# A change to a kernel

A Trainium2 kernel in raw Bass. Each change is traced through the code before it is run; then its result is given, and at the end why.

## The kernel

This version passes the check below. Parts that the changes do not touch are left out, as marked.

~~~python
import concourse.bass as bass
from concourse import mybir
from contextlib import ExitStack
def gat_stack(nc, x, adj_t, w0, w0_t, a0, w_out, b_out, w1_t, w1, r1, w2, w2_t, av2, w3, w3_t, av3, out):
    fp32, bf16, i32 = mybir.dt.float32, mybir.dt.bfloat16, mybir.dt.int32
    ALU, ACT, AX = mybir.AluOpType, mybir.ActivationFunctionType, mybir.AxisListType
    N, D = x.shape
    H = w0.shape[0]
    P = 128
    NT = N // P
    CH = N // 2
    NK = CH // P
    VW = D + 1
    RING = 8
    PER_BANK = 512 // VW
    NB = -(-NK // PER_BANK)
    STAGE = 5
    OUT_AT, DEN_AT = 10, 7
    Q = 32
# ... lines 20 to 27 stand in the diff
    ctx = ExitStack()
    with ctx:
        def sb(name, shape, dt=fp32):
            return ctx.enter_context(nc.sbuf_tensor(name, shape, dt))
        def sem(name):
            return ctx.enter_context(nc.semaphore(name))
        adjT = sb("adjT", [P, NT, N], bf16)
        stage = sb("stage", [P, STAGE, CH], i32)
        probs = sb("probs", [P, RING, CH])
        rho = sb("rho", [P, N])
        rho_rows = sb("rho_rows", [H, N])
        V = sb("V", [P, NT, VW])
        X = sb("X", [P, NT, D])
        hT = sb("hT", [P, N])
        rows = sb("rows", [P, 2, NK, D])
        xn = sb("xn", [P, NK, D])
        fill = sb("fill", [P, NK, D])
# ... lines 45 to 50 stand in the diff
        a0_sb = sb("a0_sb", [P, H, 2])
        aL_sb = sb("aL_sb", [P, 3, 2])
        wa0 = sb("wa0", [P, 2, H])
# ... lines 54 to 58 left out
        ident = sb("ident", [P, P])
        stats = sb("stats", [P, NT, 6])
        mv = sb("mv", [P, NT, 2])
        nwt = sb("nwt", [P, 4, NT])
        seed = sb("seed", [P, NT], i32)
        hsum = sb("hsum", [P, 4])
        hmean = sb("hmean", [P, 2])
        cmax = sb("cmax", [P, H])
        s2_col = sb("s2_col", [P, NT])
        c_row = sb("c_row", [H, 1])
        c_rep = sb("c_rep", [P, H])
        d_all = sb("d_all", [P, H, NT])
        t_all = sb("t_all", [P, H, NT])
        v_all = sb("v_all", [P, H, NT])
        t_now = sb("t_now", [P, NT])
        v_now = sb("v_now", [P, NT])
        den = sb("den", [P, 4, NK])
        empty = sb("empty", [P, 2, NK])
        rho_dram = nc.dram_tensor("rho_dram", (H, N), fp32, kind="Internal").ap()
        acc = ctx.enter_context(nc.psum_tensor("acc", [P, 2, NB, 512], fp32))
# ... lines 79 to 94 stand in the diff
        wa_ready = sem("wa_ready")
        dve_step = sem("dve_step")
# ... lines 97 to 99 left out
        rstd_ready = sem("rstd_ready")
        norm_dve = sem("norm_dve")
        norm_act = sem("norm_act")
        hT_psum = sem("hT_psum")
        hT_ready = sem("hT_ready")
        s2_psum = sem("s2_psum")
        cmax_ready = sem("cmax_ready")
        cmaxT_psum = sem("cmaxT_psum")
        c_row_ready = sem("c_row_ready")
        c_psum = sem("c_psum")
        d_ready = sem("d_ready")
        tv_ready = sem("tv_ready")
        s1_psum = sem("s1_psum")
        r_ready = sem("r_ready")
        rho_ready = sem("rho_ready")
# ... lines 115 to 120 left out
        wh_psum = sem("wh_psum")
        wh_copied = sem("wh_copied")
        s1_copied = sem("s1_copied")
        v_ready = sem("v_ready")
        probs_ready = sem("probs_ready")
# ... lines 126 to 128 left out
        rows_ready = sem("rows_ready")
# ... lines 130 to 137 left out
        block = ctx.enter_context(nc.Block())
        x_v = x.rearrange("(t p) d -> p t d", p=P)
# ... lines 140 to 152 stand in the diff
                c, j = n // NT, n % NT
                if n >= STAGE:
                    sp.wait_ge(adj_ready, n - STAGE + 1)
                sp.dma_start(stage[:, n % STAGE, :], adj_t[j * P:(j + 1) * P, c * CH:(c + 1) * CH]).then_inc(adj_in[n % STAGE], 16)
            sp.wait_ge(x_written, 10)
            sp.dma_start(out_v[:, 0:NK, :], X[:, 0:NK, :]).then_inc(out_done, 16)
            sp.wait_ge(x_written, 12)
            sp.dma_start(out_v[:, NK:NT, :], X[:, NK:NT, :]).then_inc(out_done, 16)
            sp.wait_ge(out_done, 32)
        @block.gpsimd
        def _(pool):
            nc.gpsimd.memset(ident[:, :], 0.0).then_inc(ident_zero, 1)
# ... lines 165 to 170 stand in the diff
                pool.dma_start(WLt[:, l, :], w).then_inc(w_in, 16)
            for l, a in enumerate((r1, av2, av3)):
                pool.dma_start(aL_sb[:, l, :], a).then_inc(w_in, 16)
            pool.dma_start(bias_rep[:, :], b_out.rearrange("(o d) -> o d", o=1).to_broadcast([P, D])).then_inc(w_in, 16)
            pool.dma_start(Wout[:, :, :], w_out.rearrange("(h d) o -> d h o", h=H)).then_inc(w_in, 16)
            def load_rho(h, c):
                pool.dma_start(rho[:, c * CH:(c + 1) * CH],
                               rho_dram[bass.ds(h, 1), c * CH:(c + 1) * CH].to_broadcast([P, CH])).then_inc(rho_in[c], 16)
            for i, c in enumerate((1, 0)):
                pool.wait_ge(rho_ready, 2 * i + 4)
                pool.dma_start(rho_dram[:, c * CH:(c + 1) * CH], rho_rows[:, c * CH:(c + 1) * CH]).then_inc(rho_stored, 16)
# ... lines 182 to 184 left out
            with pool.Fori(0, H - 1) as h:
                for c in range(2):
                    pool.wait_ge(probs_ready, h * (2 * NT) + (c + 1) * NT)
                    load_rho(h + 1, c)
        @block.tensor
# ... lines 190 to 219 stand in the diff
                    last = nc.tensor.matmul(group(c, k), hT[:, at:at + P], w, start=True, stop=True)
                last.then_inc(s2_psum, 1)
            def s1(k, wa_s1, bank):
                nc.tensor.matmul(bank[0:wa_s1.shape[1], :], wa_s1, hT[:, k * 512:(k + 1) * 512],
                                 start=True, stop=True).then_inc(s1_psum, 1)
            def project(q, g, w, before=None):
                if g >= 2:
                    pe.wait_ge(v_ready, q * 4 + g - 1)
                elif before is not None:
                    pe.wait_ge(x_added, before + g)
                for k in range(4):
                    j = 4 * g + k
# ... lines 232 to 244 stand in the diff
                s1(0, wa_s1, side[:, 0, :])
                s1(1, wa_s1, side[:, 1, :])
            def keep_warm(count, where):
                for k in range(count):
                    nc.tensor.matmul(where, ident[:, :], ident[:, :], start=True, stop=True)
            def late_scores(n, wa_s1, w):
# ... lines 251 to 255 left out
                s1(3, wa_s1, side[:, 1, :])
            def rest_of_wh(q, w):
# ... lines 258 to 263 stand in the diff
                    last = nc.tensor.matmul(side[:, k, 0:cols], hmean[:, 1:2].to_broadcast([P, P]),
                                            w[:, k * cols:(k + 1) * cols], start=True, stop=True)
                last.then_inc(meanw_psum, 1)
            def unit(u, c, q, asides=(), later=None):
                if later is not None:
                    pe.wait_ge(wh_copied, 2 * later)
# ... lines 270 to 279 stand in the diff
                    last.then_inc(summed, 1)
                    for at, work in asides:
                        if at == j:
                            work()
# ... lines 284 to 289 left out
            def side_free(u, q):
                pe.wait_ge(x_added, 2 * u + 1)
                pe.wait_ge(v_ready, q * 4 + 4)
# ... lines 293 to 310 left out
            def later_vectors():
                pe.wait_ge(w_in, 11 * 16)
                pe.wait_ge(meanw_ready, 1)
                for l in range(3):
                    last = nc.tensor.matmul(side[:, 0, 2 * l:2 * l + 2], WLt[:, l, :], aL_sb[:, l, :], start=True, stop=True)
                last.then_inc(waL_psum, 1)
# ... lines 317 to 342 stand in the diff
                    (11, lambda: project(h + 1, 0, w, before=4 * h + 2)),
                    (12, lambda: project(h + 1, 1, w, before=4 * h + 2)),
# ... lines 345 to 348 left out
            wa1 = wa_now[:, 0:1].to_broadcast([P, P])
# ... lines 350 to 356 left out
            pe.wait_ge(wh_copied, 1)
# ... lines 358 to 362 left out
            with pe.Fori(0, 2) as l:
                w = head_of(WL, l + 1)
                early_scores(l + 2, wa1, w)
                pe.wait_ge(wh_copied, 2 * l + 3)
# ... lines 367 to 374 left out
        def _(act):
            def cast(n0, n1):
                for n in range(n0, n1):
                    c, j = n // NT, n % NT
# ... lines 379 to 406 stand in the diff
                v_out = v_all[:, :, :] if heads > 1 else v_now[:, :]
# ... lines 408 to 432 stand in the diff
                    m = min(PER_BANK, NK - b * PER_BANK)
                    last = nc.scalar.activation(V[:, c * NK + b * PER_BANK:c * NK + b * PER_BANK + m, :],
                                                acc[:, c, b, 0:m * VW].rearrange("p (k v) -> p k v", k=m), ACT.Copy)
                last.then_inc(wh_copied, 1)
            def copy_early(n):
                copy_wh(n, 0)
                for k in range(2):
                    act.wait_ge(s1_psum, n * 4 + k + 3)
                    nc.scalar.activation(rho[:, k * 512:(k + 1) * 512], side[:, k, :], ACT.Copy).then_inc(s1_copied, 1)
# ... lines 442 to 473 left out
            def copy_transposed(u):
                for b in range(2):
                    act.wait_ge(hpT_psum, b + 1)
                    nc.scalar.activation(hpT[:, 4 * b:4 * b + 4, :], side[:, b, :].rearrange("p (k i) -> p k i", k=4),
                                         ACT.Copy).then_inc(hpT_ready, 1)
            def finish(u, c):
                act.wait_ge(rden_ready, u + 1)
# ... lines 481 to 500 stand in the diff
            cast(24, 2 * NT)
            with act.Fori(0, H - 1) as h:
# ... lines 503 to 509 stand in the diff
            finish(2 * H - 2, 0)
            fill_rows(1)
# ... lines 512 to 515 left out
            def start_layer(n, tv):
                relu_transposed(n, 1)
                copy_wh(n, 1)
                factors(n, 1)
                rho_exp(n * 4 + 2, 0, 1)
                act.wait_ge(wh_copied, 2 * n)
# ... lines 522 to 534 stand in the diff
                nonlinear(2 * l + U2, ACT.Exp)
                fill_rows(1)
# ... lines 537 to 539 left out
        def _(dve):
            steps = [0]
            base = [0]
            def link(ins):
# ... lines 544 to 558 stand in the diff
                nc.vector.memset(nwt[:, 2, first:end], 0.0)
                for k in range(first, end):
                    last = nc.vector.bn_aggr(mv[:, k, :], stats[:, k, :])
                link(last)
                y, v, s, m = (nwt[:, i, first:end] for i in range(4))
                link(nc.vector.tensor_scalar(v, mv[:, first:end, 1], EPS, None, ALU.add))
                link(nc.vector.tensor_scalar(seed[:, first:end], v.bitcast(i32), -0.5, 1597463007.0, ALU.mult, ALU.add))
                g = seed[:, first:end].bitcast(fp32)
                for it in range(3):
                    link(nc.vector.scalar_tensor_tensor(s, g, -0.5, g, ALU.mult, ALU.mult))
                    link(nc.vector.tensor_tensor(s, s, v, ALU.mult))
# ... lines 570 to 623 stand in the diff
                    to = rho[:, k * 512:(k + 1) * 512]
# ... lines 625 to 628 left out
                    else:
# ... lines 630 to 641 stand in the diff
                        if at == j:
                            work()
            def denominators(u, c, guard=True, store=False):
                dve.wait_ge(summed, (u + 1) * NT)
# ... lines 646 to 652 left out
            def divide(u, c, f):
                for k in range(NK):
                    if f is not None:
                        if k % 4 == 0:
                            dve.wait_ge(fill_ready, 2 * f + k // 4 + 1)
                        ins = nc.vector.scalar_tensor_tensor(rows[:, 0, k, :], group(c, k)[:, 0:D], den[:, 3, k:k + 1],
                                                             fill[:, k, :], ALU.mult, ALU.add)
                    else:
                        ins = nc.vector.tensor_scalar(rows[:, 0, k, :], group(c, k)[:, 0:D], den[:, 3, k:k + 1], None, ALU.mult)
# ... lines 662 to 673 left out
            def add_projection(u, c):
                for b in range(2):
                    dve.wait_ge(proj_psum, 2 * u + b + 1)
                    at = X[:, c * NK + 4 * b:c * NK + 4 * b + 4, :]
# ... lines 678 to 683 left out
            def add_elu(u, c):
                at = [X[:, c * NK + 4 * b:c * NK + 4 * b + 4, :] for b in range(2)]
                for b in range(2):
                    dve.wait_ge(rows_ready, 2 * u + b + 2)
                    last = nc.vector.scalar_tensor_tensor(at[b], rows[:, 0, 4 * b:4 * b + 4, :], 0.0, at[b], ALU.max, ALU.add)
                link(last)
                for b in range(2):
                    dve.wait_ge(act_ready, 2 * u + b + 1)
                    nc.vector.scalar_tensor_tensor(at[b], rows[:, 1, 4 * b:4 * b + 4, :], 1.0, at[b],
                                                   ALU.min, ALU.add).then_inc(x_written, 1)
            def add_gelu(u, c):
                for b in range(2):
# ... lines 696 to 708 stand in the diff
                        dve.wait_ge(rho_in[1], (h + 1) * 16)
                    elif j == 0 and not isinstance(h, int):
                        dve.wait_ge(rho_in[0], h * 16)
                    if blocks:
                        dve.wait_ge(adj_ready, c * NT + j + 1)
                return before
            def add_bias():
                dve.wait_ge(w_in, 11 * 16)
                link(nc.vector.memset(waL[:, 3, :], 0.0))
# ... lines 718 to 724 stand in the diff
                base[0] = h * PER + outside
                unit(2 * h + 1, 1, rho_and_adj(h, 1, True), head0_asides(2 * h, 0))
                dve.wait_ge(probs_ready, (2 * h + 2) * NT)
# ... lines 728 to 733 left out
            dve.wait_ge(waL_ready, 1)
# ... lines 735 to 749 stand in the diff
            def next_attention_vectors(n, l):
                dve.wait_ge(s1_psum, n * 4 + 6)
                nc.vector.tensor_copy(wa_now[:, :], waL[:, bass.ds(l, 1), :].rearrange("p a s -> p (a s)")
                                      if not isinstance(l, int) else waL[:, l, :]).then_inc(wa_ready, 1)
# ... lines 754 to 760 stand in the diff
            PER = PER_LATE
            outside, steps[0] = steps[0], 0
# ... lines 763 to 772 stand in the diff
                                  (9, lambda: link(nc.vector.tensor_scalar(X[:, :, :], X[:, :, :], 1.0, None, ALU.subtract)))))
                dve.wait_ge(rho_ready, 4 * l + 14)
# ... lines 775 to 781 stand in the diff
                assert steps[0] == PER, steps[0]
# ... lines 783 to 808 left out
~~~

## The check

Each version is built for the chip and then run in the instruction-level simulator with its race detector on. The run must end, and the outputs must be finite and agree with the reference within bounds. A version can fail by a data race, a semaphore race, a deadlock, NaN or inf, wrong values, a read of memory that it has not written, or a refusal by the build. The simulator fills memory that was never written with NaN and refuses most reads of bytes that still belong to an earlier tile.

## Change 1, to the kernel above

~~~diff
--- before.py
+++ after.py
@@ -20,8 +20,9 @@
     PER_LATE = 36
     WARM = 20
     WARM_FIRST = 28
-    WARM_START = (20, 4)
-    FIRST_SPLIT = (5, 6)
+    WARM_START = (20, 2)
+    LOG_EXP = "natural_log_exp_and_others"
+    MW = D + H
     WARM_SHORT = 4
     ALPHA, EPS = 0.2, 1e-5
     U1, U2 = 2 * H, 2 * H + 2
@@ -45,6 +46,9 @@
         hpT = sb("hpT", [P, NK, P])
         W0 = sb("W0", [P, H, D])
         Wout = sb("Wout", [P, H, D])
+        W0s = sb("W0s", [P, MW])
+        s2_all = sb("s2_all", [P, NT, H])
+        eps_col = sb("eps_col", [P, 1])
         WL = sb("WL", [P, 3, VW])
         W0t = sb("W0t", [P, H, D])
         WLt = sb("WLt", [P, 3, D])
@@ -79,16 +83,31 @@
         side = ctx.enter_context(nc.psum_tensor("side", [P, 2, 512], fp32))
         score_bank = acc[:, 0, 2, :]
         CT, CC, CW = 260, 390, 480
+        FT, FC = 140, 270
         idle = score_bank[:, CT:CT + P]
-        idle_first = acc[:, 1, 2, 0:P]
-        s1_banks = [acc[:, 1, 0, :], acc[:, 1, 1, :]]
-        first_banks = [side[:, 0, :], side[:, 1, :], acc[:, 0, 0, :], acc[:, 0, 1, :]]
+        first_scores = acc[:, 1, 2, :]
+        idle_first = first_scores[:, 300:300 + P]
+        first_banks = [side[:, 0, :], side[:, 1, :], acc[:, 1, 0, :], acc[:, 1, 1, :]]
         first_xn = [xn, rows[:, 0, :, :]]
         x_in = [sem(f"x_in{c}") for c in range(2)]
         w0_in = sem("w0_in")
         w0t_in = sem("w0t_in")
         w_in = sem("w_in")
         adj_in = [sem(f"adj_in{s}") for s in range(STAGE)]
+        eps_ready = sem("eps_ready")
+        var_ready = sem("var_ready")
+        log_ready = sem("log_ready")
+        root_ready = sem("root_ready")
+        w0s_in = sem("w0s_in")
+        first_norm_dve = sem("first_norm_dve")
+        first_norm_act = sem("first_norm_act")
+        first_hT_dve = sem("first_hT_dve")
+        first_hT_act = sem("first_hT_act")
+        first_hT_psum = sem("first_hT_psum")
+        first_wh = sem("first_wh")
+        first_v = sem("first_v")
+        first_half = sem("first_half")
+        first_copied = sem("first_copied")
         ident_zero = sem("ident_zero")
         ident_ready = sem("ident_ready")
         adj_ready = sem("adj_ready")
@@ -140,13 +159,15 @@
         out_v = out.rearrange("(t p) d -> p t d", p=P)
         def group(c, k):
             return acc[:, c, k // PER_BANK, (k % PER_BANK) * VW:(k % PER_BANK) * VW + VW]
-        def first_norm(n):
-            return isinstance(n, int) and n == 0
+        def first_group(t):
+            b, g = t // PER_BANK, t % PER_BANK
+            return acc[:, b // NB, b % NB, g * MW:(g + 1) * MW]
         @block.sync
         def _(sp):
             for c in range(2):
                 sp.dma_start(X[:, c * NK:(c + 1) * NK, :], x_v[:, c * NK:(c + 1) * NK, :]).then_inc(x_in[c], 16)
             sp.dma_start(a0_sb[:, :, :], a0).then_inc(w0t_in, 16)
+            sp.dma_start(W0s[:, 0:D], w0[0, :, :]).then_inc(w0s_in, 16)
             sp.dma_start(W0t[:, :, :], w0_t.rearrange("h d f -> d h f")).then_inc(w0t_in, 16)
             sp.dma_start(W0[:, :, :], w0.rearrange("h f d -> f h d")).then_inc(w0_in, 16)
             for n in range(2 * NT):
@@ -165,6 +186,8 @@
             pool.wait_ge(ident_zero, 1)
             nc.gpsimd.affine_select(out=ident[:, :], in_=ident[:, :], compare_op=ALU.not_equal, fill=1.0,
                                     base=0, pattern=[[-1, P]], channel_multiplier=1).then_inc(ident_ready, 1)
+            nc.gpsimd.memset(eps_col[:, :], EPS).then_inc(eps_ready, 1)
+            pool.wait_ge(x_in[1], 16)
             for l, w in enumerate((w1_t, w2, w3)):
                 pool.dma_start(WL[:, l, 0:D], w).then_inc(w_in, 16)
             for l, w in enumerate((w1, w2_t, w3_t)):
@@ -190,30 +213,32 @@
         def _(pe):
             def transpose_normed(n, c):
                 for r in range(2 * c, 2 * c + 2):
-                    pe.wait_ge(norm_act if r % 2 else norm_dve, 2 * n + c + 1)
+                    pe.wait_ge(norm_act if r % 2 else norm_dve, 2 * (n - 1) + c + 1)
                     for k in range(4):
                         last = nc.tensor.transpose(side[:, r % 2, k * P:(k + 1) * P],
                                                    xn[:, (r % 2) * 4 + k, :], ident[:, :])
                     last.then_inc(hT_psum, 1)
                 if c == 1:
                     keep_warm(WARM_SHORT, idle)
-                pe.wait_ge(hT_ready, n * 4 + 2 * c + 2)
+                pe.wait_ge(hT_ready, (n - 1) * 4 + 2 * c + 2)
                 if c == 0:
                     pe.wait_ge(wa_ready, n + 1)
-            def transpose_first(c):
-                for r in range(2 * c, 2 * c + 2):
-                    pe.wait_ge(norm_dve, c + 1)
-                    if r % 2:
-                        pe.wait_ge(norm_act, c + 1)
-                    for k in range(4):
-                        last = nc.tensor.transpose(first_banks[r][:, k * P:(k + 1) * P],
-                                                   first_xn[c][:, (r % 2) * 4 + k, :], ident[:, :])
-                    last.then_inc(hT_psum, 1)
-            def s2_of_heads(c):
-                for j in range(c * NK, (c + 1) * NK):
-                    last = nc.tensor.matmul(score_bank[:, j * H:(j + 1) * H], hT[:, j * P:(j + 1) * P],
-                                            wa0[:, 1, :], start=True, stop=True)
-                last.then_inc(s2_psum, 1)
+            def transpose_first(r):
+                pe.wait_ge(first_norm_dve, r + 1)
+                pe.wait_ge(first_norm_act, r + 1)
+                for k in range(4):
+                    last = nc.tensor.transpose(first_banks[r][:, k * P:(k + 1) * P],
+                                               first_xn[r // 2][:, (r % 2) * 4 + k, :], ident[:, :])
+                last.then_inc(first_hT_psum, 1)
+            def first_wh_and_s2():
+                pe.wait_ge(wa_ready, 1)
+                pe.wait_ge(w0s_in, 16)
+                for t in range(NT):
+                    if t % 4 == 0:
+                        pe.wait_ge(first_hT_act if t % 8 else first_hT_dve, t // 8 + 1)
+                    last = nc.tensor.matmul(first_group(t), hT[:, t * P:(t + 1) * P], W0s[:, :], start=True, stop=True)
+                    if t % PER_BANK == PER_BANK - 1 or t == NT - 1:
+                        last.then_inc(first_wh, 1)
             def wh_and_s2(c, w):
                 for k in range(NK):
                     at = (c * NK + k) * P
@@ -232,13 +257,12 @@
                     last = nc.tensor.matmul(side[:, g % 2, k * D:(k + 1) * D], hT[:, j * P:(j + 1) * P], w,
                                             start=True, stop=True)
                 last.then_inc(wh_psum, 1)
-            def spread_max(n, heads, meanwhile=None):
+            def spread_max(n, heads):
+                bank, ct, cc = (first_scores, FT, FC) if heads > 1 else (score_bank, CT, CC)
                 pe.wait_ge(cmax_ready, n + 1)
-                nc.tensor.transpose(score_bank[0:heads, CT:CT + P], cmax[:, 0:heads], ident[:, :]).then_inc(cmaxT_psum, 1)
-                if meanwhile is not None:
-                    meanwhile()
+                nc.tensor.transpose(bank[0:heads, ct:ct + P], cmax[:, 0:heads], ident[:, :]).then_inc(cmaxT_psum, 1)
                 pe.wait_ge(c_row_ready, n + 1)
-                nc.tensor.matmul(score_bank[:, CC:CC + heads], c_row[0:heads, 0:1].to_broadcast([heads, P]),
+                nc.tensor.matmul(bank[:, cc:cc + heads], c_row[0:heads, 0:1].to_broadcast([heads, P]),
                                  ident[0:heads, 0:heads], start=True, stop=True).then_inc(c_psum, 1)
             def early_scores(n, wa_s1, w):
                 wh_and_s2(0, w)
@@ -258,6 +282,8 @@
                 return ((1, lambda: project(q, 2, w)), (3, lambda: project(q, 3, w)))
             def mean_rows(m, w, heads, sem_free, value):
                 pe.wait_ge(hmean_ready, m)
+                if heads > 1:
+                    pe.wait_ge(w0_in, 16)
                 pe.wait_ge(sem_free, value)
                 cols = min(512, heads * D)
                 for k in range(heads * D // cols):
@@ -270,10 +296,17 @@
                 for j in range(NT):
                     if j == 0 and not (isinstance(u, int) and u == 0):
                         pe.wait_ge(rows_ready, 2 * u - 1)
-                    if c == 0 and j % 4 == 0:
+                    first = j == 0 and isinstance(u, int) and u == 0
+                    if first:
+                        pe.wait_ge(first_v, 1)
+                        pe.wait_ge(first_half, 1)
+                    elif c == 0 and (j % 4 == 0 or isinstance(u, int) and u == 0 and j == 1):
                         pe.wait_ge(v_ready, q * 4 + j // 4 + 1)
-                    pe.wait_ge(probs_ready, u * NT + j + 1)
+                    if not first:
+                        pe.wait_ge(probs_ready, u * NT + j + 1)
                     for k in range(NK):
+                        if first and k == NK // 2:
+                            pe.wait_ge(probs_ready, 1)
                         last = nc.tensor.matmul(group(c, k), probs[:, j % RING, k * P:(k + 1) * P], V[:, j, :],
                                                 start=(j == 0 and k % PER_BANK == 0), stop=(j == NT - 1),
                                                 skip_group_check=True)
@@ -317,26 +350,21 @@
             keep_warm(WARM_START[1], idle_first)
             wa1 = wa0[:, 0, :]
             wa_head = wa0[:, 0, 0:1].to_broadcast([P, P])
-            for c in range(2):
-                transpose_first(c)
-            pe.wait_ge(wa_ready, 1)
-            for c in range(2):
-                pe.wait_ge(hT_ready, 2 * c + 2)
-                s2_of_heads(c)
-            spread_max(0, H, lambda: s1(0, wa_head, s1_banks[0]))
-            s1(1, wa_head, s1_banks[1])
-            pe.wait_ge(w0_in, 16)
-            project(0, 0, W0[:, 0, :])
-            project(0, 1, W0[:, 0, :])
+            keep_warm(WARM_START[1], idle_first)
+            for r in range(4):
+                transpose_first(r)
+            first_wh_and_s2()
+            s1(0, wa_head, side[:, 0, :])
+            spread_max(0, H)
+            s1(1, wa_head, side[:, 1, :])
             def rows_of_heads(c):
                 pe.wait_ge(r_ready, 4 - 2 * c)
                 for k in range(2):
-                    s1(2 * c + k, wa1, s1_banks[k])
-            unit(0, 0, 0, ((0, lambda: rows_of_heads(1)), (4, lambda: rows_of_heads(0))) + rest_of_wh(0, W0[:, 0, :]) + (
-                (7, lambda: mean_rows(1, W0[:, :, :].rearrange("p h d -> p (h d)"), H, v_ready, 4)),
-                (13, later_vectors)))
+                    s1(2 * c + k, wa1, side[:, k, :])
+            unit(0, 0, 0, ((1, lambda: rows_of_heads(1)), (5, lambda: rows_of_heads(0)),
+                           (9, lambda: mean_rows(1, W0[:, :, :].rearrange("p h d -> p (h d)"), H, r_ready, 6)),
+                           (14, later_vectors)))
             pe.wait_ge(waL_ready, 1)
-            pe.wait_ge(r_ready, 6)
             with pe.Fori(0, H - 1) as h:
                 w = head_of(W0, h + 1)
                 unit(2 * h + 1, 1, h, aside(2 * h, h, head_of(Wout, h)) + (
@@ -379,28 +407,47 @@
                     act.wait_ge(adj_in[n % STAGE], 16 * (n // STAGE + 1))
                     nc.scalar.activation(adjT[:, j, c * CH:(c + 1) * CH], stage[:, n % STAGE, :], ACT.Sign).then_inc(adj_ready, 1)
             def relu_transposed(n, c):
-                act.wait_ge(rstd_ready, n + 1 if first_norm(n) else 2 * n + c)
+                act.wait_ge(rstd_ready, 2 * n + c)
                 for k in range(4, NK):
                     at = c * NK + k
                     last = nc.scalar.activation(xn[:, k, :], X[:, at, :], ACT.Identity, bias=nwt[:, 3, at:at + 1],
                                                 scale=nwt[:, 0, at:at + 1])
                 last.then_inc(norm_act, 1)
                 for r in range(2 * c, 2 * c + 2):
-                    act.wait_ge(hT_psum, n * 4 + r + 1)
+                    act.wait_ge(hT_psum, (n - 1) * 4 + r + 1)
                     nc.scalar.activation(hT[:, r * 512:(r + 1) * 512], side[:, r % 2, :], ACT.Relu,
                                          accum_out=hsum[:, r:r + 1]).then_inc(hT_ready, 1)
-            def first_relu_transposed():
+            def first_inverse_root():
+                act.wait_ge(eps_ready, 1)
+                act.wait_ge(var_ready, 1)
+                nc.scalar.activation(nwt[:, 2, :], mv[:, :, 1], ACT.Ln, bias=eps_col[:, 0:1]).then_inc(log_ready, 1)
+                act.wait_ge(log_ready, 1)
+                nc.scalar.activation(nwt[:, 0, :], nwt[:, 2, :], ACT.Exp, scale=-0.5).then_inc(root_ready, 1)
+            def first_transposed():
                 act.wait_ge(rstd_ready, 1)
-                for c in range(2):
-                    for k in range(FIRST_SPLIT[c], NK):
-                        at = c * NK + k
-                        last = nc.scalar.activation(first_xn[c][:, k, :], X[:, at, :], ACT.Identity, bias=nwt[:, 3, at:at + 1],
-                                                    scale=nwt[:, 0, at:at + 1])
-                    last.then_inc(norm_act, 1)
                 for r in range(4):
-                    act.wait_ge(hT_psum, r + 1)
+                    for k in range(2, 4):
+                        at = 4 * r + k
+                        last = nc.scalar.activation(first_xn[r // 2][:, at % NK, :], X[:, at, :], ACT.Identity,
+                                                    bias=nwt[:, 3, at:at + 1], scale=nwt[:, 0, at:at + 1])
+                    last.then_inc(first_norm_act, 1)
+                for r in (1, 3):
+                    act.wait_ge(first_hT_psum, r + 1)
                     nc.scalar.activation(hT[:, r * 512:(r + 1) * 512], first_banks[r], ACT.Relu,
-                                         accum_out=hsum[:, r:r + 1]).then_inc(hT_ready, 1)
+                                         accum_out=hsum[:, r:r + 1]).then_inc(first_hT_act, 1)
+            def first_copy_wh(b):
+                act.wait_ge(first_wh, b + 1)
+                ins = nc.scalar.activation(V[:, PER_BANK * b:PER_BANK * (b + 1), 0:D],
+                                           acc[:, 0, b, 0:PER_BANK * MW].rearrange("p (g m) -> p g m", m=MW)[:, :, 0:D], ACT.Copy)
+                ins.then_inc(first_copied, 1)
+            def first_scale_v(g):
+                for t in range(4 * g, 4 * g + 4):
+                    where = V[:, t, 0:D] if t < NK + 1 else first_group(t)[:, 0:D]
+                    last = nc.scalar.activation(V[:, t, 0:D], where, ACT.Copy, scale=v_all[:, 0, t:t + 1])
+                    if t == 0:
+                        last.then_inc(first_v, 1)
+                        rho_exp(0, 0, 1, (1,))
+                last.then_inc(v_ready, 1)
             def factors(n, heads):
                 act.wait_ge(d_ready, n + 1)
                 t_out = t_all[:, :, :] if heads > 1 else t_now[:, :]
@@ -408,25 +455,23 @@
                 d_in = d_all[:, :, :] if heads > 1 else d_all[:, 0, :]
                 nc.scalar.activation(t_out, d_in, ACT.Exp, scale=1 - ALPHA).then_inc(tv_ready, 1)
                 nc.scalar.activation(v_out, d_in, ACT.Exp, scale=ALPHA).then_inc(tv_ready, 1)
-            def rho_exp(count, c, heads):
+            def rho_exp(count, c, heads, which=(0, 1)):
                 r_buf = rho_rows if heads > 1 else rho
-                for k in range(2 * c, 2 * c + 2):
+                for k in (2 * c + i for i in which):
                     act.wait_ge(r_ready, count + k % 2 + 1)
                     nc.scalar.activation(r_buf[:, k * 512:(k + 1) * 512], r_buf[:, k * 512:(k + 1) * 512], ACT.Exp,
                                          scale=-(1 - ALPHA)).then_inc(rho_ready, 1)
-            def scale_v(q, between=None):
+            def scale_v(q):
                 for g in range(4):
-                    act.wait_ge(wh_psum, q * 4 + g + 1)
+                    act.wait_ge(wh_psum, (q - 1) * 4 + g + 1)
                     nc.scalar.activation(V[:, 4 * g:4 * g + 4, D], v_now[:, 4 * g:4 * g + 4], ACT.Copy)
                     for k in range(4):
                         last = nc.scalar.activation(V[:, 4 * g + k, 0:D], side[:, g % 2, k * D:(k + 1) * D], ACT.Copy,
                                                     scale=v_now[:, 4 * g + k:4 * g + k + 1])
                     last.then_inc(v_ready, 1)
-                    if between is not None:
-                        between(g)
             def copy_wh(n, c):
                 if c == 0:
-                    act.wait_ge(s2_psum, 2 * n + 1)
+                    act.wait_ge(s2_psum, 2 * n - 1)
                 else:
                     act.wait_ge(cmax_ready, n + 1)
                 for b in range(NB):
@@ -481,20 +526,37 @@
                 fill_rows(c)
                 nonlinear(u, ACT.Exp)
                 move_blocks(u)
+            nc.scalar.preload_act_table_set(LOG_EXP)
             act.wait_ge(wa_psum, 1)
-            nc.scalar.activation(wa0[:, :, :], score_bank[:, CW:CW + 2 * H].rearrange("p (h s) -> p s h", s=2),
-                                 ACT.Copy).then_inc(wa_ready, 1)
-            first_relu_transposed()
-            cast(0, 4)
+            wa_scores = score_bank[:, CW:CW + 2 * H].rearrange("p (h s) -> p s h", s=2)
+            nc.scalar.activation(W0s[:, D:MW], wa_scores[:, 1, :], ACT.Copy)
+            nc.scalar.activation(wa0[:, :, :], wa_scores, ACT.Copy).then_inc(wa_ready, 1)
+            first_inverse_root()
+            first_transposed()
+            for b in range(NB):
+                cast(b, b + 1)
+                first_copy_wh(b)
+            cast(3, 4)
             factors(0, H)
-            rho_exp(0, 0, 1)
+            rho_exp(0, 0, 1, (0,))
             act.wait_ge(tv_ready, 2)
-            nc.scalar.activation(v_now[:, :], v_all[:, 0, :], ACT.Copy).then_inc(tv_ready, 1)
-            act.wait_ge(tv_ready, 3)
-            scale_v(0, lambda g: (cast(4 + 3 * g, 7 + 3 * g), g == 1 and rho_exp(2, 1, H), g == 2 and rho_exp(4, 0, H)))
+            nc.scalar.activation(V[:, :, D], v_all[:, 0, :], ACT.Copy)
+            act.wait_ge(first_copied, NB)
+            first_scale_v(0)
+            cast(4, 6)
+            first_scale_v(1)
+            cast(6, 9)
+            first_scale_v(2)
+            cast(9, 12)
+            first_scale_v(3)
+            cast(12, 15)
+            rho_exp(2, 1, H)
+            cast(15, 20)
+            rho_exp(4, 0, H)
+            cast(20, 23)
             copy_mean(1, H)
             take_mean(mean_w[:, 0:D], 1)
-            cast(16, 24)
+            cast(23, 24)
             act.wait_ge(waL_psum, 1)
             nc.scalar.activation(WL[:, 0:3, D], side[:, 0, 1:6:2], ACT.Copy)
             nc.scalar.activation(waL[:, 0:3, :], side[:, 0, 0:6].rearrange("p (l s) -> p l s", l=3), ACT.Copy).then_inc(waL_ready, 1)
@@ -503,7 +565,7 @@
                 finish(2 * h, 0)
                 nc.scalar.activation(v_now[:, :], v_all[:, bass.ds(h + 1, 1), :].rearrange("p a t -> p (a t)"),
                                      ACT.Copy).then_inc(tv_ready, 1)
-                act.wait_ge(tv_ready, h + 4)
+                act.wait_ge(tv_ready, h + 3)
                 scale_v(h + 1)
                 finish(2 * h + 1, 1)
                 take_mean(mean_w[:, bass.ds((h + 1) * D, D)], h + 2)
@@ -522,13 +584,13 @@
                 act.wait_ge(tv_ready, tv)
                 scale_v_later(n, range(4))
                 rho_exp(n * 4 + 4, 1, 1)
-            start_layer(1, H + 4)
+            start_layer(1, H + 3)
             nonlinear(U1, ACT.Gelu)
             relu_transposed(2, 0)
             nonlinear(U1 + 1, ACT.Gelu)
             with act.Fori(0, 2) as l:
                 copy_early(l + 2)
-                start_layer(l + 2, 2 * l + (H + 6))
+                start_layer(l + 2, 2 * l + (H + 5))
                 copy_mean(l + 2, 1)
                 take_mean(mean_w[:, 0:D], l + (H + 1))
                 fill_rows(0)
@@ -544,15 +606,55 @@
                 steps[0] += 1
                 ins.then_inc(dve_step, 1)
                 dve.wait_ge(dve_step, base[0] + steps[0])
-            def norm(n, halves, last_added=None):
-                first, end = halves[0] * NK, (halves[-1] + 1) * NK
+            def first_norm():
+                for c in range(2):
+                    dve.wait_ge(x_in[c], 16)
+                    for k in range(c * NK, (c + 1) * NK):
+                        last = nc.vector.bn_stats(stats[:, k, :], X[:, k, :])
+                    link(last)
+                    nc.vector.memset(nwt[:, 1, c * NK:(c + 1) * NK], 0.0)
+                    for k in range(c * NK, (c + 1) * NK):
+                        last = nc.vector.bn_aggr(mv[:, k, :], stats[:, k, :])
+                last.then_inc(var_ready, 1)
+                y, s, m = (nwt[:, i, :] for i in (0, 1, 3))
+                dve.wait_ge(root_ready, 1)
+                link(nc.vector.scalar_tensor_tensor(s, y, -0.5, y, ALU.mult, ALU.mult))
+                link(nc.vector.scalar_tensor_tensor(s, mv[:, :, 1], EPS, s, ALU.add, ALU.mult))
+                link(nc.vector.scalar_tensor_tensor(y, s, 1.5, y, ALU.add, ALU.mult))
+                nc.vector.scalar_tensor_tensor(m, mv[:, :, 0], -1.0, y, ALU.mult, ALU.mult).then_inc(rstd_ready, 1)
+                for r in range(4):
+                    for k in range(2):
+                        at = 4 * r + k
+                        ins = nc.vector.tensor_scalar(first_xn[r // 2][:, at % NK, :], X[:, at, :], mv[:, at, 0:1],
+                                                      nwt[:, 0, at:at + 1], ALU.subtract, ALU.mult)
+                    ins.then_inc(first_norm_dve, 1)
+                for r in (0, 2):
+                    dve.wait_ge(first_hT_psum, r + 1)
+                    nc.vector.tensor_scalar(hT[:, r * 512:(r + 1) * 512], first_banks[r], 0.0, None,
+                                            ALU.max).then_inc(first_hT_dve, 1)
+            def first_center():
+                dve.wait_ge(first_copied, NB)
+                nc.vector.tensor_copy(s2_all[:, 0:NB * PER_BANK, :].rearrange("p (b g) h -> p b g h", g=PER_BANK),
+                                      acc[:, 0, :, 0:PER_BANK * MW].rearrange("p b (g m) -> p b g m", m=MW)[:, :, :, D:MW])
+                dve.wait_ge(first_wh, 2 * NB)
+                nc.vector.tensor_copy(s2_all[:, NB * PER_BANK:NT - 1, :].rearrange("p (b g) h -> p b g h", g=PER_BANK),
+                                      acc[:, 1, 0:2, 0:PER_BANK * MW].rearrange("p b (g m) -> p b g m", m=MW)[:, :, :, D:MW])
+                link(nc.vector.tensor_copy(s2_all[:, NT - 1, :], first_scores[:, D:MW]))
+                s2 = s2_all[:, :, :].rearrange("p t h -> p h t")
+                nc.vector.tensor_reduce(cmax[:, :], s2, AX.X, ALU.max).then_inc(cmax_ready, 1)
+                dve.wait_ge(cmaxT_psum, 1)
+                nc.vector.tensor_reduce(c_row[:, :], first_scores[0:H, FT:FT + P], AX.X, ALU.max).then_inc(c_row_ready, 1)
+                dve.wait_ge(c_psum, 1)
+                link(nc.vector.tensor_copy(c_rep[:, :], first_scores[:, FC:FC + H]))
+                nc.vector.tensor_tensor(d_all[:, :, :], s2, c_rep[:, :].rearrange("p (h t) -> p h t", t=1)
+                                        .to_broadcast([P, H, NT]), ALU.subtract).then_inc(d_ready, 1)
+            def norm(n, c, last_added=None):
+                first, end = c * NK, (c + 1) * NK
                 for k in range(first, end):
-                    if first_norm(n) and k % NK == 0:
-                        dve.wait_ge(x_in[k // NK], 16)
-                    elif isinstance(n, int) and n == 1:
+                    if isinstance(n, int) and n == 1:
                         if k == first:
                             dve.wait_ge(dve_step, last_added)
-                    elif not first_norm(n) and k % 4 == 0:
+                    elif k % 4 == 0:
                         dve.wait_ge(x_written, (n - 2) * 4 + k // 4 + 1)
                     last = nc.vector.bn_stats(stats[:, k, :], X[:, k, :])
                 link(last)
@@ -570,54 +672,48 @@
                     link(nc.vector.scalar_tensor_tensor(y, s, 1.5, g, ALU.add, ALU.mult))
                     g = y
                 nc.vector.scalar_tensor_tensor(m, mv[:, first:end, 0], -1.0, y, ALU.mult, ALU.mult).then_inc(rstd_ready, 1)
-                for c in halves:
-                    if not first_norm(n):
-                        dve.wait_ge(hT_psum, n * 4 + 2 * c)
-                    for k in range(FIRST_SPLIT[c] if first_norm(n) else 4):
-                        at = c * NK + k
-                        ins = nc.vector.tensor_scalar((first_xn[c] if first_norm(n) else xn)[:, k, :], X[:, at, :], mv[:, at, 0:1], nwt[:, 0, at:at + 1],
-                                                      ALU.subtract, ALU.mult)
-                    ins.then_inc(norm_dve, 1)
+                dve.wait_ge(hT_psum, (n - 1) * 4 + 2 * c)
+                for k in range(4):
+                    at = c * NK + k
+                    ins = nc.vector.tensor_scalar(xn[:, k, :], X[:, at, :], mv[:, at, 0:1], nwt[:, 0, at:at + 1],
+                                                  ALU.subtract, ALU.mult)
+                ins.then_inc(norm_dve, 1)
             def last_columns(to, c):
                 full = NK // PER_BANK
                 nc.vector.tensor_copy(to[:, 0:full * PER_BANK].rearrange("p (b g) -> p b g", g=PER_BANK),
                                       acc[:, c, 0:full, D:D + PER_BANK * VW - D:VW])
                 link(nc.vector.tensor_copy(to[:, full * PER_BANK:NK],
                                            acc[:, c, full, D:D + (NK - full * PER_BANK - 1) * VW + 1:VW]))
-            def center(n, heads):
-                if heads == 1:
-                    dve.wait_ge(wh_copied, 2 * n - 1)
-                    nc.vector.tensor_copy(s2_col[:, 0:NK], V[:, 0:NK, D])
-                dve.wait_ge(s2_psum, 2 * n + 2)
-                if heads > 1:
-                    s2 = score_bank[:, 0:NT * heads].rearrange("p (t h) -> p h t", h=heads)
+            def center(n):
+                dve.wait_ge(wh_copied, 2 * n - 1)
+                nc.vector.tensor_copy(s2_col[:, 0:NK], V[:, 0:NK, D])
+                dve.wait_ge(s2_psum, 2 * n)
+                last_columns(s2_col[:, NK:NT], 1)
+                nc.vector.tensor_reduce(cmax[:, 0:1], s2_col[:, :], AX.X, ALU.max).then_inc(cmax_ready, 1)
+                dve.wait_ge(cmaxT_psum, n + 1)
+                nc.vector.tensor_reduce(c_row[0:1, :], score_bank[0:1, CT:CT + P], AX.X, ALU.max).then_inc(c_row_ready, 1)
+                dve.wait_ge(c_psum, n + 1)
+                link(nc.vector.tensor_copy(c_rep[:, 0:1], score_bank[:, CC:CC + 1]))
+                nc.vector.tensor_scalar(d_all[:, 0, :], s2_col[:, :], c_rep[:, 0:1], None, ALU.subtract).then_inc(d_ready, 1)
+            def mean(n, m):
+                if isinstance(n, int):
+                    dve.wait_ge(first_hT_act, 2)
+                    dve.wait_ge(first_hT_dve, 2)
+                    link(nc.vector.tensor_reduce(hsum[:, 0:4:2], hT[:, :].rearrange("p (r i) -> p r i", r=4)[:, 0:4:2, :],
+                                                 AX.X, ALU.add))
                 else:
-                    last_columns(s2_col[:, NK:NT], 1)
-                    s2 = s2_col[:, :]
-                nc.vector.tensor_reduce(cmax[:, 0:heads], s2, AX.X, ALU.max).then_inc(cmax_ready, 1)
-                dve.wait_ge(cmaxT_psum, n + 1)
-                nc.vector.tensor_reduce(c_row[0:heads, :], score_bank[0:heads, CT:CT + P], AX.X, ALU.max).then_inc(c_row_ready, 1)
-                dve.wait_ge(c_psum, n + 1)
-                link(nc.vector.tensor_copy(c_rep[:, 0:heads], score_bank[:, CC:CC + heads]))
-                if heads > 1:
-                    last = nc.vector.tensor_tensor(d_all[:, :, :], s2, c_rep[:, 0:heads].rearrange("p (h t) -> p h t", t=1)
-                                                   .to_broadcast([P, heads, NT]), ALU.subtract)
-                else:
-                    last = nc.vector.tensor_scalar(d_all[:, 0, :], s2, c_rep[:, 0:1], None, ALU.subtract)
-                last.then_inc(d_ready, 1)
-            def mean(n, m):
-                dve.wait_ge(hT_ready, n * 4 + 4)
+                    dve.wait_ge(hT_ready, n * 4)
                 link(nc.vector.tensor_reduce(hmean[:, 0:1], hsum[:, :], AX.X, ALU.add))
                 nc.vector.tensor_scalar(hmean[:, 1:2], hmean[:, 0:1], 1.0 / N, None, ALU.mult).then_inc(hmean_ready, 1)
             def r_rows_of_heads(c):
                 for k in range(2):
                     dve.wait_ge(s1_psum, 5 - 2 * c + k)
-                    nc.vector.tensor_scalar(rho_rows[:, (2 * c + k) * 512:(2 * c + k + 1) * 512], s1_banks[k][0:H, :],
+                    nc.vector.tensor_scalar(rho_rows[:, (2 * c + k) * 512:(2 * c + k + 1) * 512], side[0:H, k, :],
                                             c_row[:, 0:1], 0.0, ALU.add, ALU.max).then_inc(r_ready, 1)
             def r_of_first_head():
                 for k in range(2):
                     dve.wait_ge(s1_psum, k + 1)
-                    nc.vector.tensor_scalar(rho[:, k * 512:(k + 1) * 512], s1_banks[k], c_rep[:, 0:1], 0.0,
+                    nc.vector.tensor_scalar(rho[:, k * 512:(k + 1) * 512], side[:, k, :], c_rep[:, 0:1], 0.0,
                                             ALU.add, ALU.max).then_inc(r_ready, 1)
             def r_rows(n, c, heads):
                 for k in range(2 * c, 2 * c + 2):
@@ -630,12 +726,20 @@
                         dve.wait_ge(s1_psum, n * 4 + k + 3)
                         s1_rows = side[:, k % 2, :]
                     nc.vector.tensor_scalar(to, s1_rows, c_s[0:m, 0:1], 0.0, ALU.add, ALU.max).then_inc(r_ready, 1)
-            def unit(u, c, before=None, asides=()):
+            def unit(u, c, before=None, asides=(), t_now=t_now):
                 for j in range(NT):
                     if before is not None:
                         before(j)
                     if not (isinstance(u, int) and u * NT + j < RING):
                         dve.wait_ge(summed, u * NT + j - RING + 1)
+                    if j == 0 and isinstance(u, int) and u == 0:
+                        dve.wait_ge(rho_ready, 1)
+                        nc.vector.scalar_tensor_tensor(probs[:, 0, 0:512], rho[:, 0:512], t_now[:, 0:1], adjT[:, 0, 0:512],
+                                                       ALU.max, ALU.mult).then_inc(first_half, 1)
+                        dve.wait_ge(rho_ready, 2)
+                        nc.vector.scalar_tensor_tensor(probs[:, 0, 512:CH], rho[:, 512:CH], t_now[:, 0:1], adjT[:, 0, 512:CH],
+                                                       ALU.max, ALU.mult).then_inc(probs_ready, 1)
+                        continue
                     nc.vector.scalar_tensor_tensor(probs[:, j % RING, :], rho[:, c * CH:(c + 1) * CH], t_now[:, j:j + 1],
                                                    adjT[:, j, c * CH:(c + 1) * CH], ALU.max, ALU.mult).then_inc(probs_ready, 1)
                     for at, work in asides:
@@ -696,13 +800,13 @@
                     at = X[:, c * NK + 4 * b:c * NK + 4 * b + 4, :]
                     dve.wait_ge(act_ready, 2 * u + b + 1)
                     nc.vector.tensor_tensor(at, at, rows[:, 1, 4 * b:4 * b + 4, :], ALU.add).then_inc(x_written, 1)
-            norm(0, (0, 1))
-            center(0, H)
+            first_norm()
+            first_center()
             r_of_first_head()
             dve.wait_ge(tv_ready, 1)
-            nc.vector.tensor_copy(t_now[:, :], t_all[:, 0, :]).then_inc(rows_ready, 1)
-            dve.wait_ge(rows_ready, 1)
-            dve.wait_ge(rho_ready, 2)
+            def first_t():
+                nc.vector.tensor_copy(t_now[:, :], t_all[:, 0, :]).then_inc(rows_ready, 1)
+                dve.wait_ge(rows_ready, 1)
             def rho_and_adj(h, c, blocks):
                 def before(j):
                     if j == 0 and c == 1:
@@ -718,7 +822,8 @@
                 nc.vector.tensor_tensor(X[:, :, :], X[:, :, :], bias_rep[:, :].rearrange("p (a d) -> p a d", a=1)
                                         .to_broadcast([P, NT, D]), ALU.add).then_inc(x_added, 1)
                 dve.wait_ge(x_added, 1)
-            unit(0, 0, rho_and_adj(0, 0, True), ((3, lambda: r_rows_of_heads(1)), (4, lambda: mean(0, 1)), (6, lambda: r_rows_of_heads(0)), (8, add_bias)))
+            unit(0, 0, rho_and_adj(0, 0, True), ((5, lambda: r_rows_of_heads(1)), (6, lambda: mean(0, 1)), (9, lambda: r_rows_of_heads(0)), (12, add_bias),
+                                                   (15, first_t)), t_all[:, 0, :])
             PER = 1 + 2 * 4
             outside, steps[0] = steps[0], 0
             with dve.Fori(0, H - 1) as h:
@@ -735,15 +840,15 @@
             nc.vector.tensor_copy(wa_now[:, :], waL[:, 0, :]).then_inc(wa_ready, 1)
             dve.wait_ge(x_added, 4 * H - 1)
             last_link = base[0] + steps[0]
-            norm(1, (0,), last_link)
+            norm(1, 0, last_link)
             for _, work in head0_asides(2 * H - 1, 1, store=False):
                 work()
             dve.wait_ge(x_added, 4 * H + 1)
             last_link = base[0] + steps[0]
-            norm(1, (1,), last_link)
-            center(1, 1)
+            norm(1, 1, last_link)
+            center(1)
             r_rows(1, 0, 1)
-            dve.wait_ge(tv_ready, H + 3)
+            dve.wait_ge(tv_ready, H + 2)
             dve.wait_ge(rho_ready, 8)
             unit(U1, 0, None, ((5, lambda: r_rows(1, 1, 1)),))
             dve.wait_ge(rho_ready, 10)
@@ -754,7 +859,7 @@
             unit(U1 + 1, 1, None, ((DEN_AT, lambda: denominators(U1, 0, False)),
                                    (DEN_AT + 1, lambda: divide(U1, 0, None)),
                                    (DEN_AT + 4, lambda: add_gelu(U1, 0)),
-                                   (15, lambda: (next_attention_vectors(1, 1), norm(2, (0,))))))
+                                   (15, lambda: (next_attention_vectors(1, 1), norm(2, 0)))))
             denominators(U1 + 1, 1, False)
             divide(U1 + 1, 1, None)
             add_gelu(U1 + 1, 1)
@@ -763,10 +868,10 @@
             with dve.Fori(0, 2) as l:
                 base[0] = l * PER + outside
                 n, u, f = l + 2, 2 * l + U2, 2 * l + 2 * H
-                norm(n, (1,))
-                center(n, 1)
+                norm(n, 1)
+                center(n)
                 r_rows(n, 0, 1)
-                dve.wait_ge(tv_ready, 2 * l + (H + 5))
+                dve.wait_ge(tv_ready, 2 * l + (H + 4))
                 dve.wait_ge(rho_ready, 4 * l + 12)
                 unit(u, 0, None, ((2, lambda: mean(n, n)),
                                   (5, lambda: r_rows(n, 1, 1)),
@@ -775,7 +880,7 @@
                 unit(u + 1, 1, None, ((DEN_AT, lambda: denominators(u, 0)),
                                       (DEN_AT + 2, lambda: divide(u, 0, f)),
                                       (DEN_AT + 4, lambda: add_elu(u, 0)),
-                                      (15, lambda: (next_attention_vectors(n, l + 2), norm(n + 1, (0,))))))
+                                      (15, lambda: (next_attention_vectors(n, l + 2), norm(n + 1, 0)))))
                 denominators(u + 1, 1)
                 divide(u + 1, 1, f + 1)
                 add_elu(u + 1, 1)
~~~

### Trace

1. Hunks in order.
 - Constants: `WARM_START`, `LOG_EXP`, `MW`; `FIRST_SPLIT` goes.
 - New SBUF `W0s`, `s2_all`, `eps_col`.
 - `first_scores` is acc[1,2]; `first_banks` become side 0, side 1, acc[1,0], acc[1,1]; fourteen semaphores are added and `s1_banks` goes.
 - `first_group` is added, with a `W0s` load and an `eps_col` memset.
 - PE: layer-0 transposes, `first_wh_and_s2`, `spread_max` bank choice, shifted counts, split first block, new asides.
 - ACT: Ln/Exp root, `first_copy_wh`, `first_scale_v`, new cast schedule, `tv_ready` one lower.
 - DVE: `first_norm`, `first_center`, `mean`, `center`, halves of block 0, late `first_t`.

2. Sizes. `hT` is covered by four 512 pieces, so N=2048, NT=16, NK=8. Bank index 2 with `512 // VW` is consistent with D=128, VW=129, PER_BANK=3, NB=3. H is not printed. `FT = 140` needs MW=128+H at most 140; with H=8, MW=136, and three groups take 408 of 512 columns. FT:FT+128 ends at 268, FC=270 ends at 278, and idle starts at 300. Nothing overlaps. SBUF grows by about 1 KiB at H=8; printed buffers plus the likely unseen ones stay several KiB below the limit, though some sizes are left out.

3. First norm. `bn_stats` is linked before `bn_aggr`, whose last issue raises `var_ready`. ACT waits `eps_ready` (Pool memset) and `var_ready`, writes nwt row 2, waits `log_ready`, writes row 0, raises `root_ready`. DVE then computes s=-0.5y², s=(var+EPS)s, y=(s+1.5)y, each linked. That is the Newton step for the inverse root. Shift row m follows, raising `rstd_ready` to 1. Row 1 is memset before being overwritten, ordered by var_ready, ACT, root_ready. Every row read was written.

4. Is every tile normalised? For r=0..3 DVE takes tiles 4r,4r+1 and ACT takes 4r+2,4r+3, into `first_xn[r // 2]` at `at % NK`. PE waits both semaphores at r+1 and reads slots (r%2)*4+k. At r=3 these are slots 4..7 of `rows[:, 0]`, tiles 12..15. They match.

5. Can `first_wh_and_s2` overwrite a transpose not yet read? t=0 waits dve≥1, t=4 act≥1, t=8 dve≥2, t=12 act≥2. Group 9 lands in acc[1,0], which DVE read for r=2, covered at t=8. Group 12 lands in acc[1,1], read by ACT for r=3, covered at t=12. Groups 6..8 enter the score bank after `wa_ready`, past both ACT reads there. `W0s` columns D:MW are written before the instruction raising `wa_ready` on FIFO ACT; columns 0:D are covered by `w0s_in`.

6. `first_wh` rises at t=2,5,8,11,14,15: six, equal to `2 * NB`. ACT reads acc[0,b] at b+1, while PE has moved to another bank. DVE reads acc[0] only after `first_copied` 3, so neither ACT nor PE is in those banks. It reads acc[1] at 6. Tiles 0..8, 9..14 and 15 fill all sixteen columns of `s2_all`. The copy patterns are [P,3,3,H] and [P,2,3,H], one PSUM input, fp32.

7. Score spread: PE writes acc[1,2] only after `cmax_ready`, following DVE's read, then after `c_row_ready`. A start flag clears bits, not data (the Trainium skill, PSUM page), so group 15's columns survive for `first_scale_v(3)`. ACT gets there after `d_ready`, hence after PE's last write and DVE's last read of that bank.

8. V. Tiles 0..8 are raw copies scaled in place after `first_copied` 3; tiles 9..15 come from PSUM. Boundary `NK + 1` is 9, matching. Column D comes from `v_all` after `tv_ready` 2. Tile 0 raises `first_v`; PE at j=1 waits v_ready≥1, at j=4 ≥2, at j=12 ≥4. Unit 1's overwrite of acc[1] therefore follows ACT's reads.

9. Block 0 halves. DVE waits rho_ready 1 for columns 0:512, raising `first_half`; then 2, raising probs_ready to 1. PE runs k=0..3 after the first and waits probs_ready at k=4. Column k*128 at k=4 is 512. Total probs_ready stays 16. The `continue` skips asides at 0, but none is placed there.

10. Does the aside order deadlock? PE s1(2), s1(3) run at j=1 after r_ready 2, already raised by `r_of_first_head`. DVE j=5 waits s1_psum 3,4 and raises r_ready 3,4. PE j=5 needs 4 and sends s1_psum 5,6. DVE j=9 raises r_ready 5,6; its ring wait is summed≥2. PE j=9 needs hmean (DVE j=6) and r_ready 6. ACT has cast 15 blocks before waiting r_ready 3,4, and 20 before 5,6, beyond DVE's need of 6 and 10. `copy_mean` follows 23 casts, so DVE j=15 has its block. PE j=14 waits meanw_ready, which then closes. No cycle appears.

11. Could `side` be overwritten early? s1(0) and s1(1) follow the hT reads by dve≥1 and act≥1. Later writes wait r_ready 2, 4, 6. `later_vectors` waits `meanw_ready`. The `w0_in` wait removed from before project now sits in `mean_rows`, ahead of the loop's W0 uses.

12. Counts. tv_ready is 2, then 3 at h=0 (`h + 3`), H+1 after the loop, H+3 after factors(1); DVE waits H+2. Loop l uses 2l+H+4 and 2l+H+5. s2_psum gives 1,2 at n=1 against 2n-1,2n. hT_psum, hT_ready and wh_psum lose four, norm_dve and norm_act lose two, and each printed wait is shifted by that. rstd_ready starts at 1 and n=1 waits 2: correct. wa_ready, cmax_ready, d_ready and s1_psum (six) are unchanged.

13. `t_now` is now copied at j=15 while unit 0 reads `t_all[:, 0, :]`, guarded by tv_ready 1. rows_ready still becomes 1 before unit 1, whose PE wait is 2u-1=1. The first writer of `v_now` is the h=0 copy; its printed readers come later.

14. `mean`: DVE sums hT quarters 0 and 2 into hsum 0,2; ACT accumulates 1,3; both counts are awaited at 2. The printed call with an integer n is only n=0, and n=2,3 wait hT_ready 8,12.

15. ACT tables: `natural_log_exp_and_others` holds both Ln and Exp, and Copy, Identity and Relu are filler (the Trainium skill, ScalarE page). Accuracy is helped by the Newton step. The Trainium skill does not say how `preload_act_table_set` checks its argument.

16. Weighing: no fault was found. The riskiest access is group 9 onward over the transposed banks in acc[1], closed by `pe.wait_ge(first_hT_act if t % 8 else first_hT_dve, t // 8 + 1)`. Remaining risk lies in left-out lines using the shifted counts. The forecast is a pass.

Verdict before the run: it passes the check (chance of passing: 82 in 100).

### Result

The version passed the check. It also gave the right result on a Trainium2 chip.

## Why change 1 passed

A near version failed with a data race:

~~~text
PsumBankConflict: PSUM bank conflict (core 0): DVE READ(acc) and the earlier Activation READ(acc) both use PSUM bank 0, partitions 0-31, and nothing orders them: the earlier instruction is Activation instruction #16 and engine DVE is only synchronized with Activation instructions through #13.
Prior Instruction I-2004 : ACT Activation wait:S[first_wh]>=1 out=[dt.float32@V_set:[[2064, 128], [129, 3], [1, 128]]] in=[dt.float32@acc_set:[[3072, 128], [136, 3], [1, 128]], 0, 1, 0] func=ActivationFunctionType.Copy  update:S[first_copied]++1
[cut]
~~~

From that version to this one:

~~~diff
--- before.py
+++ after.py
@@ -634,5 +634,5 @@
                                             ALU.max).then_inc(first_hT_dve, 1)
             def first_center():
-                dve.wait_ge(first_wh, NB)
+                dve.wait_ge(first_copied, NB)
                 nc.vector.tensor_copy(s2_all[:, 0:NB * PER_BANK, :].rearrange("p (b g) h -> p b g h", g=PER_BANK),
                                       acc[:, 0, :, 0:PER_BANK * MW].rearrange("p b (g m) -> p b g m", m=MW)[:, :, :, D:MW])
~~~

The easiest place to break is bank sharing between ACT and DVE in `acc[:, 0]`. `first_copy_wh` has ACT copy the first 128 columns of each 136-column group into `V`. `first_center` has DVE copy columns `D:MW` of the same banks into `s2_all`. The columns differ, but the banks and partitions are the same. The PSUM page counts two engines reading one bank and quadrant at once as a collision, even on disjoint columns.

The near version had `dve.wait_ge(first_wh, NB)`. That value shows that PE finished three banks, not that ACT has copied from them. ACT waits on the same semaphore (`S[first_wh]>=1` for bank 0), so both readers could start with nothing between them. The message names this pair: the ACT read is instruction #16, updating `first_copied`, and DVE is synchronized only through #13.

This version waits `dve.wait_ge(first_copied, NB)`. `first_copied` rises once per ACT copy, on the copy itself, so 3 means all three reads are complete. PE has left those banks too, since each copy waits for its bank's last matmul.

The second DVE copy reads `acc[:, 1]` after `first_wh` reaches `2 * NB` = 6. ACT's later reads there, in `first_scale_v`, come after `factors` waits for `d_ready`.

The trace in hindsight. The forecast was right. Step 6 decided it: it names `first_copied` 3 as what keeps ACT out of the banks DVE reads. Steps 5, 7, 8 and 11 close other bank reuses.



Step 2 guessed H=8 and MW=136; the message's `[136,3]` access confirms both. Its space estimate rested partly on buffers left out, and the build accepted it. Step 15 left the argument of `preload_act_table_set` open; the build and the chip run accept it. Step 16's doubt about shifted counts in left-out lines is settled for this run by the pass. Step 16 ranked group 9 onward as riskiest, while the near failure lay in step 6's pair.

To carry over. When a new DVE read shares a PSUM bank and quadrant with a new ACT read, check that one of them is ordered behind the other's read, as DVE is here by waiting on the semaphore ACT's read raises, and not only behind the PE semaphore that both readers wait for; disjoint columns do not help.
